# Software-pipelining the dense layers of one batch tile behind the transposes and Gram products of the next, with finer one-hot pick semaphores, weight loads moved to the sync queue and one field moved from one-hot to gather

A Trainium2 kernel in raw Bass, reviewed for correctness before it was run.

## The reference

~~~python
import numpy as np
import jax
import jax.numpy as jnp
def _softmax(x, axis=-1):
    return jax.nn.softmax(x, axis=axis)
def _gelu(x):
    return jax.nn.gelu(x, approximate=True)
def _silu(x):
    return jax.nn.silu(x)
def _sigmoid(x):
    return jax.nn.sigmoid(x)
def _layernorm(x, axis=-1, eps=1e-05):
    m = jnp.mean(x, axis=axis, keepdims=True)
    v = jnp.var(x, axis=axis, keepdims=True)
    return (x - m) / jnp.sqrt(v + eps)
def _scatter_add(tgt, idx, src, axis=0):
    return tgt.at[idx].add(src)
def _segment_sum(src, seg, n):
    return jax.ops.segment_sum(src, seg, n)
kernel_name = 'mk_dlrm_tower_d1_rec_r8_db43e5'
def setup_inputs(seed: int=0):
    np.random.seed(seed)
    _w = jnp.asarray
    def _rec_inputs():
        import jax
        import jax.numpy as jnp
        _tk = jax.random.key(seed)
        ids = jnp.stack([jax.random.randint(jax.random.fold_in(_tk, 200 + f), (512,), 0, v, jnp.int32) for f, v in enumerate([1000, 1250, 1250, 12500, 1000, 1250, 12500, 1000, 125000, 1250, 1250, 1000, 1000, 1000, 1250, 1000, 12500, 1000, 12500, 12500, 1250, 1250, 12500, 1000, 1250, 12500])], axis=1)
        tbl_0 = 0.05 * jax.random.normal(jax.random.fold_in(_tk, 500 + 0), (1000, 128), jnp.float32)
        tbl_1 = 0.05 * jax.random.normal(jax.random.fold_in(_tk, 500 + 1), (1250, 128), jnp.float32)
        tbl_2 = 0.05 * jax.random.normal(jax.random.fold_in(_tk, 500 + 2), (1250, 128), jnp.float32)
        tbl_3 = 0.05 * jax.random.normal(jax.random.fold_in(_tk, 500 + 3), (12500, 128), jnp.float32)
        tbl_4 = 0.05 * jax.random.normal(jax.random.fold_in(_tk, 500 + 4), (1000, 128), jnp.float32)
        tbl_5 = 0.05 * jax.random.normal(jax.random.fold_in(_tk, 500 + 5), (1250, 128), jnp.float32)
        tbl_6 = 0.05 * jax.random.normal(jax.random.fold_in(_tk, 500 + 6), (12500, 128), jnp.float32)
        tbl_7 = 0.05 * jax.random.normal(jax.random.fold_in(_tk, 500 + 7), (1000, 128), jnp.float32)
        tbl_8 = 0.05 * jax.random.normal(jax.random.fold_in(_tk, 500 + 8), (125000, 128), jnp.float32)
        tbl_9 = 0.05 * jax.random.normal(jax.random.fold_in(_tk, 500 + 9), (1250, 128), jnp.float32)
        tbl_10 = 0.05 * jax.random.normal(jax.random.fold_in(_tk, 500 + 10), (1250, 128), jnp.float32)
        tbl_11 = 0.05 * jax.random.normal(jax.random.fold_in(_tk, 500 + 11), (1000, 128), jnp.float32)
        tbl_12 = 0.05 * jax.random.normal(jax.random.fold_in(_tk, 500 + 12), (1000, 128), jnp.float32)
        tbl_13 = 0.05 * jax.random.normal(jax.random.fold_in(_tk, 500 + 13), (1000, 128), jnp.float32)
        tbl_14 = 0.05 * jax.random.normal(jax.random.fold_in(_tk, 500 + 14), (1250, 128), jnp.float32)
        tbl_15 = 0.05 * jax.random.normal(jax.random.fold_in(_tk, 500 + 15), (1000, 128), jnp.float32)
        tbl_16 = 0.05 * jax.random.normal(jax.random.fold_in(_tk, 500 + 16), (12500, 128), jnp.float32)
        tbl_17 = 0.05 * jax.random.normal(jax.random.fold_in(_tk, 500 + 17), (1000, 128), jnp.float32)
        tbl_18 = 0.05 * jax.random.normal(jax.random.fold_in(_tk, 500 + 18), (12500, 128), jnp.float32)
        tbl_19 = 0.05 * jax.random.normal(jax.random.fold_in(_tk, 500 + 19), (12500, 128), jnp.float32)
        tbl_20 = 0.05 * jax.random.normal(jax.random.fold_in(_tk, 500 + 20), (1250, 128), jnp.float32)
        tbl_21 = 0.05 * jax.random.normal(jax.random.fold_in(_tk, 500 + 21), (1250, 128), jnp.float32)
        tbl_22 = 0.05 * jax.random.normal(jax.random.fold_in(_tk, 500 + 22), (12500, 128), jnp.float32)
        tbl_23 = 0.05 * jax.random.normal(jax.random.fold_in(_tk, 500 + 23), (1000, 128), jnp.float32)
        tbl_24 = 0.05 * jax.random.normal(jax.random.fold_in(_tk, 500 + 24), (1250, 128), jnp.float32)
        tbl_25 = 0.05 * jax.random.normal(jax.random.fold_in(_tk, 500 + 25), (12500, 128), jnp.float32)
        _rk = jax.random.fold_in(_tk, 7)
        r_dense_x = -0.000514642 + 1.00011 * jax.random.normal(jax.random.fold_in(_rk, 101), (512, 128), jnp.float32)
        W_top1 = 0.0456912 * jax.random.normal(jax.random.fold_in(_tk, 801), (479, 512), jnp.float32)
        W_top2 = 0.0441942 * jax.random.normal(jax.random.fold_in(_tk, 802), (512, 256), jnp.float32)
        W_top3 = 0.0625 * jax.random.normal(jax.random.fold_in(_tk, 803), (256, 1), jnp.float32)
        b_top1 = jnp.zeros((512,), jnp.float32)
        b_top2 = jnp.zeros((256,), jnp.float32)
        return (r_dense_x, ids, tbl_0, tbl_1, tbl_2, tbl_3, tbl_4, tbl_5, tbl_6, tbl_7, tbl_8, tbl_9, tbl_10, tbl_11, tbl_12, tbl_13, tbl_14, tbl_15, tbl_16, tbl_17, tbl_18, tbl_19, tbl_20, tbl_21, tbl_22, tbl_23, tbl_24, tbl_25, W_top1, b_top1, W_top2, b_top2, W_top3)
    r_dense_x, ids, tbl_0, tbl_1, tbl_2, tbl_3, tbl_4, tbl_5, tbl_6, tbl_7, tbl_8, tbl_9, tbl_10, tbl_11, tbl_12, tbl_13, tbl_14, tbl_15, tbl_16, tbl_17, tbl_18, tbl_19, tbl_20, tbl_21, tbl_22, tbl_23, tbl_24, tbl_25, W_top1, b_top1, W_top2, b_top2, W_top3 = _rec_inputs()
    def _L0_rec_setup():
        import jax, jax.numpy as jnp
        import numpy as np
        F = 26
        D = 128
        B = 2048
        _TRIU_I, _TRIU_J = np.triu_indices(F + 1, k=1)
        _TRIU_I = jnp.asarray(_TRIU_I)
        _TRIU_J = jnp.asarray(_TRIU_J)
        key = jax.random.key(seed)
        k1, k2 = jax.random.split(key)
        sparse_x = jax.random.normal(k1, (B, F, D), dtype=jnp.float32)
        dense_x = jax.random.normal(k2, (B, D), dtype=jnp.float32)
        return {'sparse_x': sparse_x, 'dense_x': dense_x}
    _L0_rec_all = _L0_rec_setup()
    _L0_rec_in = {k: v for k, v in _L0_rec_all.items() if k in ()}
    del _L0_rec_all
    return {'r_dense_x': r_dense_x, 'ids': ids, 'tbl_0': tbl_0, 'tbl_1': tbl_1, 'tbl_2': tbl_2, 'tbl_3': tbl_3, 'tbl_4': tbl_4, 'tbl_5': tbl_5, 'tbl_6': tbl_6, 'tbl_7': tbl_7, 'tbl_8': tbl_8, 'tbl_9': tbl_9, 'tbl_10': tbl_10, 'tbl_11': tbl_11, 'tbl_12': tbl_12, 'tbl_13': tbl_13, 'tbl_14': tbl_14, 'tbl_15': tbl_15, 'tbl_16': tbl_16, 'tbl_17': tbl_17, 'tbl_18': tbl_18, 'tbl_19': tbl_19, 'tbl_20': tbl_20, 'tbl_21': tbl_21, 'tbl_22': tbl_22, 'tbl_23': tbl_23, 'tbl_24': tbl_24, 'tbl_25': tbl_25, 'W_top1': W_top1, 'b_top1': b_top1, 'W_top2': W_top2, 'b_top2': b_top2, 'W_top3': W_top3}
def reference(r_dense_x, ids, tbl_0, tbl_1, tbl_2, tbl_3, tbl_4, tbl_5, tbl_6, tbl_7, tbl_8, tbl_9, tbl_10, tbl_11, tbl_12, tbl_13, tbl_14, tbl_15, tbl_16, tbl_17, tbl_18, tbl_19, tbl_20, tbl_21, tbl_22, tbl_23, tbl_24, tbl_25, W_top1, b_top1, W_top2, b_top2, W_top3):
    import jax
    import jax.numpy as jnp
    def _L0_rec_ref(sparse_x, dense_x):
        import jax, jax.numpy as jnp
        import numpy as np
        F = 26
        D = 128
        B = 2048
        _TRIU_I, _TRIU_J = np.triu_indices(F + 1, k=1)
        _TRIU_I = jnp.asarray(_TRIU_I)
        _TRIU_J = jnp.asarray(_TRIU_J)
        combined = jnp.concatenate([sparse_x, dense_x[:, None, :]], axis=1)
        interact = jnp.einsum('bfd,bgd->bfg', combined, combined)
        return interact[:, _TRIU_I, _TRIU_J]
    e = jnp.stack([tbl_0[ids[:, 0]], tbl_1[ids[:, 1]], tbl_2[ids[:, 2]], tbl_3[ids[:, 3]], tbl_4[ids[:, 4]], tbl_5[ids[:, 5]], tbl_6[ids[:, 6]], tbl_7[ids[:, 7]], tbl_8[ids[:, 8]], tbl_9[ids[:, 9]], tbl_10[ids[:, 10]], tbl_11[ids[:, 11]], tbl_12[ids[:, 12]], tbl_13[ids[:, 13]], tbl_14[ids[:, 14]], tbl_15[ids[:, 15]], tbl_16[ids[:, 16]], tbl_17[ids[:, 17]], tbl_18[ids[:, 18]], tbl_19[ids[:, 19]], tbl_20[ids[:, 20]], tbl_21[ids[:, 21]], tbl_22[ids[:, 22]], tbl_23[ids[:, 23]], tbl_24[ids[:, 24]], tbl_25[ids[:, 25]]], axis=1)
    z = _L0_rec_ref(e, r_dense_x)
    z = z.reshape(z.shape[0], -1)
    h = jnp.concatenate([z, r_dense_x], axis=1)
    h = jnp.maximum(h @ W_top1 + b_top1, 0.0)
    h = jnp.maximum(h @ W_top2 + b_top2, 0.0)
    y = h @ W_top3
    return y
_drawn_inputs = setup_inputs
def setup_inputs(seed=0):
    import zlib
    import numpy as np
    out = dict(_drawn_inputs(seed))
    spreads = {'b_top1': (0.0, 0.1), 'b_top2': (0.0, 0.1)}
    factors = {}
    for name, (base, spread) in spreads.items():
        noise = np.random.default_rng([zlib.crc32(name.encode()), seed]).standard_normal(out[name].shape)
        drawn = base * np.exp(spread * noise) if base else spread * noise
        out[name] = jnp.asarray(drawn.astype(out[name].dtype))
    for name, factor in factors.items():
        out[name] = (out[name] * factor).astype(out[name].dtype)
    return out
~~~

## The kernel before

This version passed the check below.

~~~python
from contextlib import ExitStack
import numpy as np
import concourse.bass as bass
from concourse import mybir
P = 128
B = 512
D = 128
N_FIELDS = 26
N_SLOTS = 27
N1, N2 = 512, 256
TILES = B // P
Q = 4
G = P // Q
PAD = 32
ONEHOT = [0, 4, 7, 11, 12, 13]
OH_CHUNKS = 8
OH_K = 1000 // OH_CHUNKS
GATHERED = [f for f in range(N_FIELDS) if f not in ONEHOT]
NG = len(GATHERED)
NO = len(ONEHOT)
SLOT_FIELD = [N_FIELDS] + GATHERED + ONEHOT
NT = -(-(NG + 1) // 4)
NJ = N_SLOTS - 1
SETS = 4
SET_G = G // SETS
RECTS = [(1, 2)] + [(j, 3) for j in range(3, N_SLOTS, 3)]
NC = 3
def rect_at(r):
    return sum(nj * (j0 + nj - 1) for j0, nj in RECTS[:r])
N_PACKED = rect_at(len(RECTS))
assert N_PACKED <= NC * P
ACT_RECTS = [8, 7]
ALU = mybir.AluOpType
ACT = mybir.ActivationFunctionType
F32 = mybir.dt.float32
F16 = mybir.dt.float16
BF16 = mybir.dt.bfloat16
I32 = mybir.dt.int32
def tower(nc, dense, ids, ids_by_field, tables, w1_pairs, w1_dense, b1, w2, b2, w3, out):
    with ExitStack() as ctx:
        def sb(name, shape, dt=F32):
            return ctx.enter_context(nc.sbuf_tensor(name, shape, dt))
        def psum(name, shape):
            return ctx.enter_context(nc.psum_tensor(name, shape, F32))
        def sem(name):
            return ctx.enter_context(nc.semaphore(name))
        ids_sb = sb("ids_sb", [P, TILES, N_FIELDS], I32)
        dense_sb = sb("dense_sb", [P, TILES, D])
        rows = sb("rows", [P, TILES, NG, D])
        xt = sb("xt", [P, TILES, P, PAD])
        dense_t = sb("dense_t", [P, TILES, P])
        gram_sb = sb("gram_sb", [P, NJ, G])
        pairs = sb("pairs", [P, NJ, PAD])
        packed = sb("packed", [P, NC * P])
        pairs_t = sb("pairs_t", [P, NC, P])
        h1 = sb("h1", [P, N1 // P, P])
        h2 = sb("h2", [P, N2 // P, P])
        y_sb = sb("y_sb", [P, TILES])
        w1p_sb = sb("w1p_sb", [P, NC, N1])
        w1d_sb = sb("w1d_sb", [P, N1])
        w2_sb = sb("w2_sb", [P, N1 // P, N2])
        w3_sb = sb("w3_sb", [P, N2 // P])
        b1_sb = sb("b1_sb", [P, N1 // P])
        b2_sb = sb("b2_sb", [P, N2 // P])
        ident = sb("ident", [P, P])
        row_of = sb("row_of", [P, OH_CHUNKS], I32)
        row_f = sb("row_f", [P, OH_CHUNKS])
        id_rows = sb("id_rows", [P, NO, B], I32)
        id16 = sb("id16", [P, 2, B], F16)
        onehot = sb("onehot", [P, 2, OH_CHUNKS, B], BF16)
        table = sb("table", [P, 3, OH_CHUNKS, D])
        rest = sb("rest", [P, 2, OH_CHUNKS, D])
        low = sb("low", [P, 2, OH_CHUNKS, D], BF16)
        tr_ps = [psum(f"tr_ps{i}", [P, 4, P]) for i in range(2)]
        gram_ps = [psum(f"gram_ps{i}", [P, 2, 512]) for i in range(2)]
        act_ps = psum("act_ps", [P, 512])
        dve_ps = psum("dve_ps", [P, 512])
        pick_ps = [act_ps, dve_ps]
        ids_in = sem("ids_in")
        dense_in = sem("dense_in")
        weights_in = sem("weights_in")
        id_rows_in = sem("id_rows_in")
        table_in = [sem(f"table_in{i}") for i in range(3)]
        gathered = [[sem(f"gathered{t}_{n}") for n in range(NT)] for t in range(TILES)]
        ident_zero = sem("ident_zero")
        consts = sem("consts")
        row_ready = sem("row_ready")
        pad_zero = sem("pad_zero")
        id16_ready = sem("id16_ready")
        rest_ready = sem("rest_ready")
        picks_ready = sem("picks_ready")
        pick_done = sem("pick_done")
        pick_out = sem("pick_out")
        tr_ready = sem("tr_ready")
        tr_out_dve = sem("tr_out_dve")
        tr_out_act = sem("tr_out_act")
        gram_ready = sem("gram_ready")
        gram_out_dve = sem("gram_out_dve")
        gram_out_act = sem("gram_out_act")
        pairs_ready = sem("pairs_ready")
        packed_dve = sem("packed_dve")
        packed_act = sem("packed_act")
        back_ready = sem("back_ready")
        back_out_dve = sem("back_out_dve")
        back_out_act = sem("back_out_act")
        h1_ready = sem("h1_ready")
        h1_out_dve = sem("h1_out_dve")
        h1_out_act = sem("h1_out_act")
        h2_ready = sem("h2_ready")
        h2_out_dve = sem("h2_out_dve")
        h2_out_act = sem("h2_out_act")
        y_ready = sem("y_ready")
        y_out = sem("y_out")
        stored = sem("stored")
        block = ctx.enter_context(nc.Block())
        def bank_slots(n):
            return range(4 * n, min(4 * n + 4, NG + 1))
        def gram_block(s, q):
            return gram_sb[PAD * q:PAD * (q + 1), :, s * SET_G:(s + 1) * SET_G].rearrange("i j (b g) -> i j b g", b=2)
        def gram_block_ps(s, q):
            v = gram_ps[s % 2][PAD * q:PAD * (q + 1), :, 0:4 * Q * NJ].rearrange("i b (g n) -> i b g n", g=4)
            return v[:, :, :, q * NJ:(q + 1) * NJ].rearrange("i b g j -> i j b g")
        def high_half(ap):
            v = ap.bitcast(BF16)
            return v.rearrange("p c (d h) -> p c d h", h=2)[:, :, :, 1]
        def group_order(bank, w):
            return bank[:, 0:w, :].rearrange("d s (q g) -> d g q s", q=Q)
        def tile_slots(t, n):
            w = len(bank_slots(n))
            return xt[:, t, :, 4 * n:4 * n + w].rearrange("d (g q) s -> d g q s", q=Q)
        def rect(r):
            j0, nj = RECTS[r]
            ni = j0 + nj - 1
            to = packed[:, rect_at(r):rect_at(r) + nj * ni].rearrange("p (j i) -> p j i", j=nj)
            return to, pairs[:, j0 - 1:j0 - 1 + nj, 0:ni]
        @block.sync
        def _(sp):
            sp.dma_start(ids_sb[:], ids.rearrange("(p t) f -> p t f", t=TILES)).then_inc(ids_in, 16)
            for o in range(NO):
                if o == 0:
                    sp.dma_start(id_rows[0:OH_K], ids_by_field.rearrange("(a o) b -> a o b", a=1)
                                 .to_broadcast([OH_K, NO, B])).then_inc(id_rows_in, 16)
                if o >= 3:
                    sp.wait_ge(pick_done, o - 2)
                sp.dma_start(table[0:OH_K, o % 3], tables[ONEHOT[o]].rearrange("(p c) d -> p c d", c=OH_CHUNKS)
                             ).then_inc(table_in[o % 3], 16)
                if o == 0:
                    sp.dma_start(dense_sb[:], dense.rearrange("(p t) d -> p t d", t=TILES)).then_inc(dense_in, 16)
            sp.wait_ge(y_out, TILES)
            sp.dma_start(out.rearrange("(p t) o -> p (t o)", t=TILES), y_sb[:]).then_inc(stored, 16)
            sp.wait_ge(stored, 16)
        @block.gpsimd
        def _(pool):
            pool.memset(ident[:], 0.0).then_inc(ident_zero, 1)
            pool.iota(row_of[:], pattern=[[1, OH_CHUNKS]], base=0, channel_multiplier=OH_CHUNKS).then_inc(row_ready, 1)
            pool.wait_ge(ident_zero, 1)
            pool.affine_select(out=ident[:], in_=ident[:], compare_op=ALU.not_equal, fill=1.0, base=0,
                               pattern=[[-1, P]], channel_multiplier=1).then_inc(consts, 1)
            pool.wait_ge(ids_in, 16)
            for t in range(TILES):
                for s in range(1, NG + 1):
                    f = SLOT_FIELD[s]
                    pool.indirect_dma_start(rows[:, t, s - 1, :], None, tables[f],
                                            bass.IndirectOffsetOnAxis(ids_sb[:, t, f:f + 1], 0)
                                            ).then_inc(gathered[t][s // 4], 16)
        @block.scalar
        def _(act):
            act.dma_start(w1p_sb[:], w1_pairs).then_inc(weights_in, 16)
            act.dma_start(w1d_sb[:], w1_dense).then_inc(weights_in, 16)
            act.dma_start(w2_sb[:], w2.rearrange("(c k) n -> k c n", k=P)).then_inc(weights_in, 16)
            act.dma_start(w3_sb[:], w3).then_inc(weights_in, 16)
            act.dma_start(b1_sb[:], b1).then_inc(weights_in, 16)
            act.dma_start(b2_sb[:], b2).then_inc(weights_in, 16)
            for o in range(NO):
                act.wait_ge(pick_done, o + 1)
                act.activation(xt[:, :, :, NG + 1 + o], pick_ps[o % 2][:].rearrange("d (t p) -> d t p", t=TILES),
                               ACT.Copy).then_inc(pick_out, 1)
            act.wait_ge(weights_in, 96)
            with act.Fori(0, TILES) as t:
                for n in range(1, NT, 2):
                    w = len(bank_slots(n))
                    act.wait_ge(tr_ready, t * NT + (n + 1))
                    act.activation(tile_slots(t, n), group_order(tr_ps[1], w), ACT.Copy).then_inc(tr_out_act, 1)
                act.wait_ge(pairs_ready, t + 1)
                for s in range(SETS):
                    act.wait_ge(gram_ready, t * SETS + (s + 1))
                    for q in (0, 1):
                        last = act.activation(gram_block(s, q), gram_block_ps(s, q), ACT.Copy)
                    last.then_inc(gram_out_act, 1)
                act.wait_ge(pairs_ready, t + 2)
                for r in ACT_RECTS:
                    last = act.activation(*rect(r), ACT.Copy)
                last.then_inc(packed_act, 1)
                act.wait_ge(back_ready, t + 1)
                act.activation(pairs_t[:, 0, :], act_ps[:, 0:P], ACT.Copy).then_inc(back_out_act, 1)
                act.wait_ge(h1_ready, t + 1)
                for m in (0, 1):
                    last = act.activation(h1[:, m, :], act_ps[:, m * P:(m + 1) * P], ACT.Relu, bias=b1_sb[:, m:m + 1])
                last.then_inc(h1_out_act, 1)
                act.wait_ge(h2_ready, t + 1)
                act.activation(h2[:, 0, :], act_ps[:, 0:P], ACT.Relu, bias=b2_sb[:, 0:1]).then_inc(h2_out_act, 1)
        @block.vector
        def _(dve):
            dve.memset(xt[:, :, :, N_SLOTS:PAD].rearrange("d t p s -> d (t p) s"), 0.0).then_inc(pad_zero, 1)
            dve.memset(packed[:, N_PACKED:], 0.0).then_inc(pairs_ready, 1)
            dve.wait_ge(row_ready, 1)
            dve.tensor_copy(row_f[:], row_of[:]).then_inc(row_ready, 1)
            dve.wait_ge(row_ready, 2)
            dve.wait_ge(id_rows_in, 16)
            for o in range(NO):
                b = o % 2
                if o >= 2:
                    dve.wait_ge(pick_done, o - 1)
                dve.tensor_copy(id16[0:OH_K, b], id_rows[0:OH_K, o]).then_inc(id16_ready, 1)
                dve.wait_ge(table_in[o % 3], 16 * (o // 3 + 1))
                dve.tensor_tensor(rest[0:OH_K, b], table[0:OH_K, o % 3], high_half(table[0:OH_K, o % 3]),
                                  ALU.subtract).then_inc(rest_ready, 1)
                dve.wait_ge(id16_ready, o + 1)
                for c in range(OH_CHUNKS):
                    dve.tensor_scalar(onehot[0:OH_K, b, c], id16[0:OH_K, b], row_f[0:OH_K, c:c + 1], None,
                                      ALU.is_equal)
                dve.wait_ge(rest_ready, o + 1)
                dve.tensor_tensor(low[0:OH_K, b], rest[0:OH_K, b], high_half(rest[0:OH_K, b]),
                                  ALU.subtract).then_inc(picks_ready, 1)
            dve.wait_ge(weights_in, 96)
            with dve.Fori(0, TILES) as t:
                for n in range(0, NT, 2):
                    w = len(bank_slots(n))
                    dve.wait_ge(tr_ready, t * NT + (n + 1))
                    if n == 0:
                        dve.tensor_copy(dense_t[:, t, :], tr_ps[0][:, 0, :])
                    dve.tensor_copy(tile_slots(t, n), group_order(tr_ps[0], w)).then_inc(tr_out_dve, 1)
                for s in range(SETS):
                    dve.wait_ge(gram_ready, t * SETS + (s + 1))
                    for q in (2, 3):
                        last = dve.tensor_copy(gram_block(s, q), gram_block_ps(s, q))
                    last.then_inc(gram_out_dve, 1)
                dve.wait_ge(gram_out_act, t * SETS + SETS)
                dve.wait_ge(gram_out_dve, t * SETS + SETS)
                dve.transpose(pairs[:].rearrange("p j i -> p (j i)"), gram_sb[:].rearrange("p j g -> p (j g)")
                              ).then_inc(pairs_ready, 1)
                dve.wait_ge(pairs_ready, t + 2)
                for r in range(len(RECTS)):
                    if r not in ACT_RECTS:
                        last = dve.tensor_copy(*rect(r))
                last.then_inc(packed_dve, 1)
                dve.wait_ge(back_ready, t + 1)
                dve.tensor_copy(pairs_t[:, 1:NC, :], dve_ps[:, 0:(NC - 1) * P]).then_inc(back_out_dve, 1)
                dve.wait_ge(h1_ready, t + 1)
                for m in (2, 3):
                    last = dve.tensor_scalar(h1[:, m, :], dve_ps[:, (m - 2) * P:(m - 1) * P], b1_sb[:, m:m + 1], 0.0,
                                             ALU.add, ALU.max)
                last.then_inc(h1_out_dve, 1)
                dve.wait_ge(h2_ready, t + 1)
                dve.tensor_scalar(h2[:, 1, :], dve_ps[:, 0:P], b2_sb[:, 1:2], 0.0,
                                  ALU.add, ALU.max).then_inc(h2_out_dve, 1)
                dve.wait_ge(y_ready, t + 1)
                dve.tensor_copy(y_sb[:, bass.ds(t, 1)], dve_ps[:, 0:1]).then_inc(y_out, 1)
        @block.tensor
        def _(pe):
            for o in range(NO):
                b = o % 2
                pe.wait_ge(picks_ready, o + 1)
                if o >= 2:
                    pe.wait_ge(pick_out, o - 1)
                for c in range(OH_CHUNKS):
                    parts = (high_half(table[0:OH_K, o % 3]), high_half(rest[0:OH_K, b]), low[0:OH_K, b])
                    for k, part in enumerate(parts):
                        last = pe.matmul(pick_ps[b][:], part[:, c, :], onehot[0:OH_K, b, c, :],
                                         start=(c == 0 and k == 0), stop=(c == OH_CHUNKS - 1 and k == 2))
                last.then_inc(pick_done, 1)
            pe.wait_ge(consts, 1)
            pe.wait_ge(dense_in, 16)
            for t in range(TILES):
                for n in range(NT):
                    pe.wait_ge(gathered[t][n], 16 * len([s for s in bank_slots(n) if s]))
                    before = t * ((NT + 1) // 2) + n // 2 if n % 2 == 0 else t * (NT // 2) + n // 2
                    if before:
                        pe.wait_ge(tr_out_dve if n % 2 == 0 else tr_out_act, before)
                    for s in bank_slots(n):
                        src = rows[:, t, s - 1, :] if s else dense_sb[:, t, :]
                        last = pe.transpose(tr_ps[n % 2][:, s % 4, :], src, ident[:])
                    last.then_inc(tr_ready, 1)
                pe.wait_ge(tr_out_dve, (t + 1) * ((NT + 1) // 2))
                pe.wait_ge(tr_out_act, (t + 1) * (NT // 2))
                if t == 0:
                    pe.wait_ge(pad_zero, 1)
                    pe.wait_ge(pick_out, NO)
                for s in range(SETS):
                    n = t * SETS + s
                    if n >= 2:
                        pe.wait_ge(gram_out_act, n - 1)
                        pe.wait_ge(gram_out_dve, n - 1)
                    for k in range(SET_G):
                        g = s * SET_G + k
                        group = xt[:, t, Q * g:Q * (g + 1), :]
                        last = pe.matmul(gram_ps[s % 2][:, k // 4, (k % 4) * Q * NJ:(k % 4 + 1) * Q * NJ],
                                         group, group[:, :, 1:N_SLOTS], start=True, stop=True)
                    last.then_inc(gram_ready, 1)
                pe.wait_ge(packed_act, t + 1)
                pe.wait_ge(packed_dve, t + 1)
                for c in range(NC):
                    last = pe.transpose(dve_ps[:, (c - 1) * P:c * P] if c else act_ps[:, 0:P], packed[:, c * P:(c + 1) * P], ident[:])
                last.then_inc(back_ready, 1)
                pe.wait_ge(back_out_act, t + 1)
                pe.wait_ge(back_out_dve, t + 1)
                if t == 0:
                    pe.wait_ge(weights_in, 96)
                for m in range(N1 // P):
                    dst = (act_ps if m < 2 else dve_ps)[:, m % 2 * P:(m % 2 + 1) * P]
                    pe.matmul(dst, w1d_sb[:, m * P:(m + 1) * P], dense_t[:, t, :], start=True, stop=False)
                    for c in range(NC):
                        last = pe.matmul(dst, w1p_sb[:, c, m * P:(m + 1) * P], pairs_t[:, c, :],
                                         start=False, stop=(c == NC - 1))
                last.then_inc(h1_ready, 1)
                pe.wait_ge(h1_out_act, t + 1)
                pe.wait_ge(h1_out_dve, t + 1)
                for m in range(N2 // P):
                    for c in range(N1 // P):
                        last = pe.matmul((act_ps, dve_ps)[m][:, 0:P], w2_sb[:, c, m * P:(m + 1) * P], h1[:, c, :],
                                         start=(c == 0), stop=(c == N1 // P - 1))
                last.then_inc(h2_ready, 1)
                pe.wait_ge(h2_out_act, t + 1)
                pe.wait_ge(h2_out_dve, t + 1)
                for c in range(N2 // P):
                    last = pe.matmul(dve_ps[:, 0:1], h2[:, c, :], w3_sb[:, c:c + 1], start=(c == 0),
                                     stop=(c == N2 // P - 1))
                last.then_inc(y_ready, 1)
def pair_row(i, j):
    a, b = sorted((SLOT_FIELD[i], SLOT_FIELD[j]))
    return a * (2 * N_SLOTS - a - 1) // 2 + (b - a - 1)
def kernel(**inputs):
    import concourse.bacc as bacc
    from concourse.bass_utils import run_bass_kernel_spmd as run
    a = {k: np.ascontiguousarray(v) for k, v in inputs.items()}
    w1 = a["W_top1"]
    n_pairs = N_SLOTS * (N_SLOTS - 1) // 2
    w1_pairs = np.zeros((P, NC, N1), w1.dtype)
    for r, (j0, nj) in enumerate(RECTS):
        for j in range(j0, j0 + nj):
            for i in range(j):
                c, k = divmod(rect_at(r) + (j - j0) * (j0 + nj - 1) + i, P)
                w1_pairs[k, c] = w1[pair_row(i, j)]
    laid = {
        "dense": a["r_dense_x"],
        "ids": a["ids"],
        "ids_by_field": np.ascontiguousarray(
            a["ids"].reshape(Q, G, TILES, N_FIELDS).transpose(3, 2, 1, 0).reshape(N_FIELDS, B)[ONEHOT]),
        "w1_pairs": w1_pairs,
        "w1_dense": np.ascontiguousarray(w1[n_pairs:]),
        "b1": np.ascontiguousarray(a["b_top1"].reshape(N1 // P, P).T),
        "w2": a["W_top2"],
        "b2": np.ascontiguousarray(a["b_top2"].reshape(N2 // P, P).T),
        "w3": np.ascontiguousarray(a["W_top3"].reshape(N2 // P, P).T),
    }
    for f in range(N_FIELDS):
        laid[f"table{f}"] = a[f"tbl_{f}"]
    nc = bacc.Bacc("TRN2", target_bir_lowering=False, num_devices=1)
    ap = {k: nc.dram_tensor(k, v.shape, mybir.dt.from_np(v.dtype), kind="ExternalInput").ap() for k, v in laid.items()}
    out = nc.dram_tensor("y", (B, 1), F32, kind="ExternalOutput").ap()
    tower(nc, ap["dense"], ap["ids"], ap["ids_by_field"], [ap[f"table{f}"] for f in range(N_FIELDS)],
          ap["w1_pairs"], ap["w1_dense"], ap["b1"], ap["w2"], ap["b2"], ap["w3"], out)
    return run(nc, [laid], core_ids=[0]).results[0]["y"]
~~~

## The change

The change keeps TensorE busy by delaying the three dense layers of tile t-1 into step t. They are interleaved with tile t's transposes (EARLY and LATE banks) and its Gram sets, and ScalarE and VectorE run a peeled first step, a loop from 1, and an epilogue. The packed pairs are transposed back through the `tr_ps` banks, so the dense part of the first layer can be accumulated in `act_ps`/`dve_ps` beforehand. The one-hot picks start part by part as the one-hot, rest and low operands become ready. Field 13 moves to the gathers, and the weight loads move to the sync queue behind the first tables.

~~~diff
--- before.py
+++ after.py
@@ -11,16 +11,20 @@
 TILES = B // P
 Q = 4
 G = P // Q
 PAD = 32
-ONEHOT = [0, 4, 7, 11, 12, 13]
+ONEHOT = [0, 4, 7, 11, 12]
 OH_CHUNKS = 8
 OH_K = 1000 // OH_CHUNKS
 GATHERED = [f for f in range(N_FIELDS) if f not in ONEHOT]
 NG = len(GATHERED)
 NO = len(ONEHOT)
 SLOT_FIELD = [N_FIELDS] + GATHERED + ONEHOT
 NT = -(-(NG + 1) // 4)
+TR_OUT = [(NT + 1) // 2, NT // 2]
+EARLY, LATE = range(NT - 2), range(NT - 2, NT)
+TABLES = 3
+WEIGHTS = 6 * 16
 NJ = N_SLOTS - 1
 SETS = 4
 SET_G = G // SETS
 RECTS = [(1, 2)] + [(j, 3) for j in range(3, N_SLOTS, 3)]
@@ -67,9 +71,9 @@
         row_f = sb("row_f", [P, OH_CHUNKS])
         id_rows = sb("id_rows", [P, NO, B], I32)
         id16 = sb("id16", [P, 2, B], F16)
         onehot = sb("onehot", [P, 2, OH_CHUNKS, B], BF16)
-        table = sb("table", [P, 3, OH_CHUNKS, D])
+        table = sb("table", [P, TABLES, OH_CHUNKS, D])
         rest = sb("rest", [P, 2, OH_CHUNKS, D])
         low = sb("low", [P, 2, OH_CHUNKS, D], BF16)
         tr_ps = [psum(f"tr_ps{i}", [P, 4, P]) for i in range(2)]
         gram_ps = [psum(f"gram_ps{i}", [P, 2, 512]) for i in range(2)]
@@ -78,18 +82,19 @@
         pick_ps = [act_ps, dve_ps]
         ids_in = sem("ids_in")
         dense_in = sem("dense_in")
         weights_in = sem("weights_in")
-        id_rows_in = sem("id_rows_in")
-        table_in = [sem(f"table_in{i}") for i in range(3)]
+        id_row_in = [sem(f"id_row_in{o}") for o in range(NO)]
+        table_in = [sem(f"table_in{i}") for i in range(TABLES)]
         gathered = [[sem(f"gathered{t}_{n}") for n in range(NT)] for t in range(TILES)]
         ident_zero = sem("ident_zero")
-        consts = sem("consts")
+        ident_ready = sem("ident_ready")
         row_ready = sem("row_ready")
         pad_zero = sem("pad_zero")
         id16_ready = sem("id16_ready")
         rest_ready = sem("rest_ready")
-        picks_ready = sem("picks_ready")
+        onehot_ready = sem("onehot_ready")
+        low_ready = sem("low_ready")
         pick_done = sem("pick_done")
         pick_out = sem("pick_out")
         tr_ready = sem("tr_ready")
         tr_out_dve = sem("tr_out_dve")
@@ -136,17 +141,21 @@
         @block.sync
         def _(sp):
             sp.dma_start(ids_sb[:], ids.rearrange("(p t) f -> p t f", t=TILES)).then_inc(ids_in, 16)
             for o in range(NO):
-                if o == 0:
-                    sp.dma_start(id_rows[0:OH_K], ids_by_field.rearrange("(a o) b -> a o b", a=1)
-                                 .to_broadcast([OH_K, NO, B])).then_inc(id_rows_in, 16)
-                if o >= 3:
-                    sp.wait_ge(pick_done, o - 2)
-                sp.dma_start(table[0:OH_K, o % 3], tables[ONEHOT[o]].rearrange("(p c) d -> p c d", c=OH_CHUNKS)
-                             ).then_inc(table_in[o % 3], 16)
-                if o == 0:
+                sp.dma_start(id_rows[0:OH_K, o], ids_by_field[o:o + 1].to_broadcast([OH_K, B])).then_inc(id_row_in[o], 16)
+                if o >= TABLES:
+                    sp.wait_ge(pick_done, o - TABLES + 1)
+                sp.dma_start(table[0:OH_K, o % TABLES], tables[ONEHOT[o]].rearrange("(p c) d -> p c d", c=OH_CHUNKS)
+                             ).then_inc(table_in[o % TABLES], 16)
+                if o == TABLES - 1:
                     sp.dma_start(dense_sb[:], dense.rearrange("(p t) d -> p t d", t=TILES)).then_inc(dense_in, 16)
+                    sp.dma_start(w1p_sb[:], w1_pairs).then_inc(weights_in, 16)
+                    sp.dma_start(w1d_sb[:], w1_dense).then_inc(weights_in, 16)
+                    sp.dma_start(w2_sb[:], w2.rearrange("(c k) n -> k c n", k=P)).then_inc(weights_in, 16)
+                    sp.dma_start(w3_sb[:], w3).then_inc(weights_in, 16)
+                    sp.dma_start(b1_sb[:], b1).then_inc(weights_in, 16)
+                    sp.dma_start(b2_sb[:], b2).then_inc(weights_in, 16)
             sp.wait_ge(y_out, TILES)
             sp.dma_start(out.rearrange("(p t) o -> p (t o)", t=TILES), y_sb[:]).then_inc(stored, 16)
             sp.wait_ge(stored, 16)
         @block.gpsimd
@@ -154,9 +163,9 @@
             pool.memset(ident[:], 0.0).then_inc(ident_zero, 1)
             pool.iota(row_of[:], pattern=[[1, OH_CHUNKS]], base=0, channel_multiplier=OH_CHUNKS).then_inc(row_ready, 1)
             pool.wait_ge(ident_zero, 1)
             pool.affine_select(out=ident[:], in_=ident[:], compare_op=ALU.not_equal, fill=1.0, base=0,
-                               pattern=[[-1, P]], channel_multiplier=1).then_inc(consts, 1)
+                               pattern=[[-1, P]], channel_multiplier=1).then_inc(ident_ready, 1)
             pool.wait_ge(ids_in, 16)
             for t in range(TILES):
                 for s in range(1, NG + 1):
                     f = SLOT_FIELD[s]
@@ -164,78 +173,117 @@
                                             bass.IndirectOffsetOnAxis(ids_sb[:, t, f:f + 1], 0)
                                             ).then_inc(gathered[t][s // 4], 16)
         @block.scalar
         def _(act):
-            act.dma_start(w1p_sb[:], w1_pairs).then_inc(weights_in, 16)
-            act.dma_start(w1d_sb[:], w1_dense).then_inc(weights_in, 16)
-            act.dma_start(w2_sb[:], w2.rearrange("(c k) n -> k c n", k=P)).then_inc(weights_in, 16)
-            act.dma_start(w3_sb[:], w3).then_inc(weights_in, 16)
-            act.dma_start(b1_sb[:], b1).then_inc(weights_in, 16)
-            act.dma_start(b2_sb[:], b2).then_inc(weights_in, 16)
             for o in range(NO):
                 act.wait_ge(pick_done, o + 1)
                 act.activation(xt[:, :, :, NG + 1 + o], pick_ps[o % 2][:].rearrange("d (t p) -> d t p", t=TILES),
                                ACT.Copy).then_inc(pick_out, 1)
-            act.wait_ge(weights_in, 96)
-            with act.Fori(0, TILES) as t:
-                for n in range(1, NT, 2):
-                    w = len(bank_slots(n))
-                    act.wait_ge(tr_ready, t * NT + (n + 1))
-                    act.activation(tile_slots(t, n), group_order(tr_ps[1], w), ACT.Copy).then_inc(tr_out_act, 1)
-                act.wait_ge(pairs_ready, t + 1)
-                for s in range(SETS):
+            act.wait_ge(weights_in, WEIGHTS)
+            def transposed(t, banks):
+                for n in banks:
+                    if n % 2 == 1:
+                        act.wait_ge(tr_ready, t * NT + (n + 1))
+                        act.activation(tile_slots(t, n), group_order(tr_ps[1], len(bank_slots(n))), ACT.Copy
+                                       ).then_inc(tr_out_act, 1)
+            def gram(t, sets):
+                for s in sets:
                     act.wait_ge(gram_ready, t * SETS + (s + 1))
                     for q in (0, 1):
                         last = act.activation(gram_block(s, q), gram_block_ps(s, q), ACT.Copy)
                     last.then_inc(gram_out_act, 1)
+            def first_layer(n):
+                act.wait_ge(back_ready, n)
+                act.activation(pairs_t[:, 0, :], tr_ps[1][:, 0, :], ACT.Copy).then_inc(back_out_act, 1)
+                act.wait_ge(h1_ready, n)
+                for m in (0, 1):
+                    last = act.activation(h1[:, m, :], act_ps[:, m * P:(m + 1) * P], ACT.Relu, bias=b1_sb[:, m:m + 1])
+                last.then_inc(h1_out_act, 1)
+            def second_layer(n):
+                act.wait_ge(h2_ready, n)
+                act.activation(h2[:, 0, :], act_ps[:, 0:P], ACT.Relu, bias=b2_sb[:, 0:1]).then_inc(h2_out_act, 1)
+            def step(t, first):
+                transposed(t, EARLY)
+                if not first:
+                    first_layer(t)
+                transposed(t, LATE)
+                act.wait_ge(pairs_ready, t + 1)
+                gram(t, (0, 1))
+                if not first:
+                    second_layer(t)
+                gram(t, (2, 3))
                 act.wait_ge(pairs_ready, t + 2)
                 for r in ACT_RECTS:
                     last = act.activation(*rect(r), ACT.Copy)
                 last.then_inc(packed_act, 1)
-                act.wait_ge(back_ready, t + 1)
-                act.activation(pairs_t[:, 0, :], act_ps[:, 0:P], ACT.Copy).then_inc(back_out_act, 1)
-                act.wait_ge(h1_ready, t + 1)
-                for m in (0, 1):
-                    last = act.activation(h1[:, m, :], act_ps[:, m * P:(m + 1) * P], ACT.Relu, bias=b1_sb[:, m:m + 1])
-                last.then_inc(h1_out_act, 1)
-                act.wait_ge(h2_ready, t + 1)
-                act.activation(h2[:, 0, :], act_ps[:, 0:P], ACT.Relu, bias=b2_sb[:, 0:1]).then_inc(h2_out_act, 1)
+            step(0, True)
+            with act.Fori(1, TILES) as t:
+                step(t, False)
+            first_layer(TILES)
+            second_layer(TILES)
         @block.vector
         def _(dve):
             dve.memset(xt[:, :, :, N_SLOTS:PAD].rearrange("d t p s -> d (t p) s"), 0.0).then_inc(pad_zero, 1)
             dve.memset(packed[:, N_PACKED:], 0.0).then_inc(pairs_ready, 1)
             dve.wait_ge(row_ready, 1)
             dve.tensor_copy(row_f[:], row_of[:]).then_inc(row_ready, 1)
             dve.wait_ge(row_ready, 2)
-            dve.wait_ge(id_rows_in, 16)
             for o in range(NO):
                 b = o % 2
+                dve.wait_ge(id_row_in[o], 16)
                 if o >= 2:
                     dve.wait_ge(pick_done, o - 1)
                 dve.tensor_copy(id16[0:OH_K, b], id_rows[0:OH_K, o]).then_inc(id16_ready, 1)
-                dve.wait_ge(table_in[o % 3], 16 * (o // 3 + 1))
-                dve.tensor_tensor(rest[0:OH_K, b], table[0:OH_K, o % 3], high_half(table[0:OH_K, o % 3]),
-                                  ALU.subtract).then_inc(rest_ready, 1)
                 dve.wait_ge(id16_ready, o + 1)
                 for c in range(OH_CHUNKS):
-                    dve.tensor_scalar(onehot[0:OH_K, b, c], id16[0:OH_K, b], row_f[0:OH_K, c:c + 1], None,
-                                      ALU.is_equal)
+                    last = dve.tensor_scalar(onehot[0:OH_K, b, c], id16[0:OH_K, b], row_f[0:OH_K, c:c + 1], None,
+                                             ALU.is_equal)
+                last.then_inc(onehot_ready, 1)
+                dve.wait_ge(table_in[o % TABLES], 16 * (o // TABLES + 1))
+                dve.tensor_tensor(rest[0:OH_K, b], table[0:OH_K, o % TABLES], high_half(table[0:OH_K, o % TABLES]),
+                                  ALU.subtract).then_inc(rest_ready, 1)
                 dve.wait_ge(rest_ready, o + 1)
                 dve.tensor_tensor(low[0:OH_K, b], rest[0:OH_K, b], high_half(rest[0:OH_K, b]),
-                                  ALU.subtract).then_inc(picks_ready, 1)
-            dve.wait_ge(weights_in, 96)
-            with dve.Fori(0, TILES) as t:
-                for n in range(0, NT, 2):
-                    w = len(bank_slots(n))
-                    dve.wait_ge(tr_ready, t * NT + (n + 1))
-                    if n == 0:
-                        dve.tensor_copy(dense_t[:, t, :], tr_ps[0][:, 0, :])
-                    dve.tensor_copy(tile_slots(t, n), group_order(tr_ps[0], w)).then_inc(tr_out_dve, 1)
-                for s in range(SETS):
+                                  ALU.subtract).then_inc(low_ready, 1)
+            dve.wait_ge(weights_in, WEIGHTS)
+            def transposed(t, banks):
+                for n in banks:
+                    if n % 2 == 0:
+                        dve.wait_ge(tr_ready, t * NT + (n + 1))
+                        if n == 0:
+                            dve.tensor_copy(dense_t[:, t, :], tr_ps[0][:, 0, :])
+                        dve.tensor_copy(tile_slots(t, n), group_order(tr_ps[0], len(bank_slots(n)))
+                                        ).then_inc(tr_out_dve, 1)
+            def gram(t, sets):
+                for s in sets:
                     dve.wait_ge(gram_ready, t * SETS + (s + 1))
                     for q in (2, 3):
                         last = dve.tensor_copy(gram_block(s, q), gram_block_ps(s, q))
                     last.then_inc(gram_out_dve, 1)
+            def first_layer(n):
+                dve.wait_ge(back_ready, n)
+                dve.tensor_copy(pairs_t[:, 1:NC, :], tr_ps[0][:, 0:NC - 1, :]).then_inc(back_out_dve, 1)
+                dve.wait_ge(h1_ready, n)
+                for m in (2, 3):
+                    last = dve.tensor_scalar(h1[:, m, :], dve_ps[:, (m - 2) * P:(m - 1) * P], b1_sb[:, m:m + 1], 0.0,
+                                             ALU.add, ALU.max)
+                last.then_inc(h1_out_dve, 1)
+            def second_layer(n):
+                dve.wait_ge(h2_ready, n)
+                dve.tensor_scalar(h2[:, 1, :], dve_ps[:, 0:P], b2_sb[:, 1:2], 0.0,
+                                  ALU.add, ALU.max).then_inc(h2_out_dve, 1)
+            def third_layer(n):
+                dve.wait_ge(y_ready, n)
+                dve.tensor_copy(y_sb[:, bass.ds(n - 1, 1)], dve_ps[:, 0:1]).then_inc(y_out, 1)
+            def step(t, first):
+                transposed(t, EARLY)
+                if not first:
+                    first_layer(t)
+                transposed(t, LATE)
+                gram(t, (0, 1))
+                if not first:
+                    second_layer(t)
+                gram(t, (2, 3))
                 dve.wait_ge(gram_out_act, t * SETS + SETS)
                 dve.wait_ge(gram_out_dve, t * SETS + SETS)
                 dve.transpose(pairs[:].rearrange("p j i -> p (j i)"), gram_sb[:].rearrange("p j g -> p (j g)")
                               ).then_inc(pairs_ready, 1)
@@ -243,51 +291,46 @@
                 for r in range(len(RECTS)):
                     if r not in ACT_RECTS:
                         last = dve.tensor_copy(*rect(r))
                 last.then_inc(packed_dve, 1)
-                dve.wait_ge(back_ready, t + 1)
-                dve.tensor_copy(pairs_t[:, 1:NC, :], dve_ps[:, 0:(NC - 1) * P]).then_inc(back_out_dve, 1)
-                dve.wait_ge(h1_ready, t + 1)
-                for m in (2, 3):
-                    last = dve.tensor_scalar(h1[:, m, :], dve_ps[:, (m - 2) * P:(m - 1) * P], b1_sb[:, m:m + 1], 0.0,
-                                             ALU.add, ALU.max)
-                last.then_inc(h1_out_dve, 1)
-                dve.wait_ge(h2_ready, t + 1)
-                dve.tensor_scalar(h2[:, 1, :], dve_ps[:, 0:P], b2_sb[:, 1:2], 0.0,
-                                  ALU.add, ALU.max).then_inc(h2_out_dve, 1)
-                dve.wait_ge(y_ready, t + 1)
-                dve.tensor_copy(y_sb[:, bass.ds(t, 1)], dve_ps[:, 0:1]).then_inc(y_out, 1)
+                if not first:
+                    third_layer(t)
+            step(0, True)
+            with dve.Fori(1, TILES) as t:
+                step(t, False)
+            first_layer(TILES)
+            second_layer(TILES)
+            third_layer(TILES)
         @block.tensor
         def _(pe):
             for o in range(NO):
                 b = o % 2
-                pe.wait_ge(picks_ready, o + 1)
                 if o >= 2:
                     pe.wait_ge(pick_out, o - 1)
-                for c in range(OH_CHUNKS):
-                    parts = (high_half(table[0:OH_K, o % 3]), high_half(rest[0:OH_K, b]), low[0:OH_K, b])
-                    for k, part in enumerate(parts):
+                parts = (high_half(table[0:OH_K, o % TABLES]), high_half(rest[0:OH_K, b]), low[0:OH_K, b])
+                for k, part in enumerate(parts):
+                    if k == 0:
+                        pe.wait_ge(table_in[o % TABLES], 16 * (o // TABLES + 1))
+                    pe.wait_ge((onehot_ready, rest_ready, low_ready)[k], o + 1)
+                    for c in range(OH_CHUNKS):
                         last = pe.matmul(pick_ps[b][:], part[:, c, :], onehot[0:OH_K, b, c, :],
                                          start=(c == 0 and k == 0), stop=(c == OH_CHUNKS - 1 and k == 2))
                 last.then_inc(pick_done, 1)
-            pe.wait_ge(consts, 1)
+            pe.wait_ge(ident_ready, 1)
             pe.wait_ge(dense_in, 16)
-            for t in range(TILES):
-                for n in range(NT):
+            def transposes(t, banks):
+                for n in banks:
                     pe.wait_ge(gathered[t][n], 16 * len([s for s in bank_slots(n) if s]))
-                    before = t * ((NT + 1) // 2) + n // 2 if n % 2 == 0 else t * (NT // 2) + n // 2
+                    out_of = (tr_out_dve, tr_out_act)[n % 2]
+                    before = t * TR_OUT[n % 2] + n // 2
                     if before:
-                        pe.wait_ge(tr_out_dve if n % 2 == 0 else tr_out_act, before)
+                        pe.wait_ge(out_of, before)
                     for s in bank_slots(n):
                         src = rows[:, t, s - 1, :] if s else dense_sb[:, t, :]
                         last = pe.transpose(tr_ps[n % 2][:, s % 4, :], src, ident[:])
                     last.then_inc(tr_ready, 1)
-                pe.wait_ge(tr_out_dve, (t + 1) * ((NT + 1) // 2))
-                pe.wait_ge(tr_out_act, (t + 1) * (NT // 2))
-                if t == 0:
-                    pe.wait_ge(pad_zero, 1)
-                    pe.wait_ge(pick_out, NO)
-                for s in range(SETS):
+            def gram(t, sets):
+                for s in sets:
                     n = t * SETS + s
                     if n >= 2:
                         pe.wait_ge(gram_out_act, n - 1)
                         pe.wait_ge(gram_out_dve, n - 1)
@@ -296,37 +339,67 @@
                         group = xt[:, t, Q * g:Q * (g + 1), :]
                         last = pe.matmul(gram_ps[s % 2][:, k // 4, (k % 4) * Q * NJ:(k % 4 + 1) * Q * NJ],
                                          group, group[:, :, 1:N_SLOTS], start=True, stop=True)
                     last.then_inc(gram_ready, 1)
+            def first_layer(t, early):
+                if t:
+                    pe.wait_ge(y_out, t)
+                for m in range(N1 // P):
+                    pe.matmul(layer_ps(m), w1d_sb[:, m * P:(m + 1) * P], dense_t[:, t, :], start=(m % 2 == 0),
+                              stop=False, skip_group_check=True)
                 pe.wait_ge(packed_act, t + 1)
                 pe.wait_ge(packed_dve, t + 1)
+                pe.wait_ge(tr_out_dve, (t + 1) * TR_OUT[0] + len([n for n in early if n % 2 == 0]))
+                pe.wait_ge(tr_out_act, (t + 1) * TR_OUT[1] + len([n for n in early if n % 2 == 1]))
                 for c in range(NC):
-                    last = pe.transpose(dve_ps[:, (c - 1) * P:c * P] if c else act_ps[:, 0:P], packed[:, c * P:(c + 1) * P], ident[:])
+                    last = pe.transpose(tr_ps[0][:, c - 1, :] if c else tr_ps[1][:, 0, :],
+                                        packed[:, c * P:(c + 1) * P], ident[:])
                 last.then_inc(back_ready, 1)
                 pe.wait_ge(back_out_act, t + 1)
                 pe.wait_ge(back_out_dve, t + 1)
-                if t == 0:
-                    pe.wait_ge(weights_in, 96)
                 for m in range(N1 // P):
-                    dst = (act_ps if m < 2 else dve_ps)[:, m % 2 * P:(m % 2 + 1) * P]
-                    pe.matmul(dst, w1d_sb[:, m * P:(m + 1) * P], dense_t[:, t, :], start=True, stop=False)
                     for c in range(NC):
-                        last = pe.matmul(dst, w1p_sb[:, c, m * P:(m + 1) * P], pairs_t[:, c, :],
-                                         start=False, stop=(c == NC - 1))
+                        last = pe.matmul(layer_ps(m), w1p_sb[:, c, m * P:(m + 1) * P], pairs_t[:, c, :],
+                                         start=False, stop=(c == NC - 1), skip_group_check=True)
                 last.then_inc(h1_ready, 1)
+            def layer_ps(m):
+                return (act_ps if m < 2 else dve_ps)[:, m % 2 * P:(m % 2 + 1) * P]
+            def second_layer(t):
                 pe.wait_ge(h1_out_act, t + 1)
                 pe.wait_ge(h1_out_dve, t + 1)
                 for m in range(N2 // P):
                     for c in range(N1 // P):
                         last = pe.matmul((act_ps, dve_ps)[m][:, 0:P], w2_sb[:, c, m * P:(m + 1) * P], h1[:, c, :],
                                          start=(c == 0), stop=(c == N1 // P - 1))
                 last.then_inc(h2_ready, 1)
+            def third_layer(t):
                 pe.wait_ge(h2_out_act, t + 1)
                 pe.wait_ge(h2_out_dve, t + 1)
                 for c in range(N2 // P):
                     last = pe.matmul(dve_ps[:, 0:1], h2[:, c, :], w3_sb[:, c:c + 1], start=(c == 0),
                                      stop=(c == N2 // P - 1))
                 last.then_inc(y_ready, 1)
+            for t in range(TILES):
+                transposes(t, EARLY)
+                if t == 1:
+                    pe.wait_ge(weights_in, WEIGHTS)
+                if t:
+                    first_layer(t - 1, EARLY)
+                transposes(t, LATE)
+                pe.wait_ge(tr_out_dve, (t + 1) * TR_OUT[0])
+                pe.wait_ge(tr_out_act, (t + 1) * TR_OUT[1])
+                if t == 0:
+                    pe.wait_ge(pad_zero, 1)
+                    pe.wait_ge(pick_out, NO)
+                gram(t, (0, 1))
+                if t:
+                    second_layer(t - 1)
+                gram(t, (2, 3))
+                if t:
+                    third_layer(t - 1)
+            first_layer(TILES - 1, [])
+            second_layer(TILES - 1)
+            third_layer(TILES - 1)
 def pair_row(i, j):
     a, b = sorted((SLOT_FIELD[i], SLOT_FIELD[j]))
     return a * (2 * N_SLOTS - a - 1) // 2 + (b - a - 1)
 def kernel(**inputs):
~~~

## The check

The check is the build for the chip, then a run in the instruction-level simulator with its race detector on. The run must end, and the outputs must be finite and agree with the reference within bounds. The ways it can end:

A. it passes
B. a data race: two accesses to the same memory (SBUF, PSUM or DRAM) that nothing orders, a PSUM bank conflict among them
C. a semaphore race: a wait that different increments can meet, or an increment or clear that is not ordered with a wait and can change what the wait sees
D. deadlock or hang: instructions wait on each other for ever, whether the build finds the cycle, the simulator stops, or the run times out
E. NaN or inf turns up in an output or on the way
F. wrong values: finite, but they differ from the reference by more than the check allows
G. a read of memory that was never written or still holds another tile's data, or an access out of bounds
H. the build refuses the kernel: no space, an operand or instruction that the hardware rules do not allow, or a check of the builder such as low-precision accumulation
I. the chip stops the program with an error

## The review, before the run

Constants: NO=5, NG=21, NT=6, TR_OUT=[3,3], EARLY = banks 0–3, LATE = banks 4–5. Bank 5 now holds slots 20 and 21, so PE waits for 32 on `gathered[t][5]`, which gets two gathers. Picks fill `xt` slots 22–26 and the memset fills 27–31, so every slot is written.

**Least trusted: first-layer accumulation.** All four dense matmuls are issued before any pair matmul, with `start=(m % 2 == 0)`. Per the Trainium skill's PSUM page, a starting matmul clears the written-bits of its whole 2 KiB bank in the quadrants it writes.
- `act_ps` and `dve_ps` are one bank each and all 128 partitions are written.
- m=0 clears `act_ps`, and m=1 finds clear bits and overwrites the stale picks or older layers. m=2 and m=3 do the same in `dve_ps`.
- The pair matmuls use `start=False` and add. A start on m=1 would have destroyed m=0's dense part, and there is none.
- The back transposes in between go to the `tr_ps` banks, so they do not disturb these bits.
- `skip_group_check=True` covers the two open groups per bank.

**Reuse of `act_ps`/`dve_ps`.**
- Before tile 0, `pe.wait_ge(pick_out, NO)` closes the pick reads.
- For later tiles, the h2 reads are closed by the `h2_out_*` waits in `third_layer`. The y read is closed by `pe.wait_ge(y_out, t)`.
- `second_layer` waits on both `h1_out_*` before overwriting.

**Reuse of `tr_ps`.**
- At step t, `first_layer(t-1, EARLY)` waits for both `tr_out_*` at 3t+2. That is exactly two EARLY banks per engine, all read out.
- LATE transposes come after PE's waits on `back_out_act` and `back_out_dve`, so the back copies are finished.
- The epilogue uses `[]` and waits for 12, the final count.
- `tr_ps[0]` is read only by VectorE and `tr_ps[1]` only by ScalarE.

**Counts.**
- `tr_ready` is 6 per tile, and waits are t*6+n+1. Back transposes use `back_ready`, so they do not disturb it.
- In loop trip t=1..3, `first_layer(t)`, `second_layer(t)` and `third_layer(t)` wait for value t, which PE posts for tile t-1. The epilogue waits for 4.
- `y_sb` columns are `n - 1` = 0..2 in the loop, then 3. `y_out` ends at 4, which the store awaits.

**Deadlock.** PE order at step t is EARLY, first layer, LATE, Gram 0–1, second layer, Gram 2–3, third layer. ScalarE and VectorE follow the same order.
- PE's Gram set 4t+2 needs 4t+1 sets out, which both engines give before they wait on `h2_ready`.
- VectorE's y copy ends its step, and PE posts `y_ready` before needing step t+1 outputs.
- `packed_* >= t` is posted at the end of step t-1.

**SBUF reuse.**
- `packed` and `pairs` are rewritten in step t only after the `back_ready` t wait. PE posts that after both `packed_*` waits and its own reads of `packed`.
- `pairs_t`, `h1` and `h2` are rewritten only after a later PE count that follows their readers.
- `gram_sb` is guarded by `pairs_ready` t+1 on ScalarE, and on VectorE by its own wait for `pairs_ready` t+1 at the end of step t-1, after the transpose.
- `dense_t` for tile t-1 is covered by `tr_out_dve` at 3t.

**Picks.**
- PE waits for `table_in`, then `onehot_ready`, `rest_ready` and `low_ready` as each part needs them.
- Start falls on k=0,c=0 and stop on k=2,c=7, which are first and last in the new order.
- Table slot 0 is reloaded for o=3 after `pick_done` 1. That follows both the PE and VectorE waits at 16, so 16 and 32 cannot be confused.
- Each id row has its own semaphore.

**DMAs.** Six weight loads share `weights_in`, and every waiter wants 96, the total. They are queued at o=2, before any SP wait. PE waits for them at t==1, before the first weight is used.

**Space.** SBUF is about 192,000 bytes per partition, under about 208 KiB. PSUM is 8 banks. There are roughly 67 semaphores.

**Numerics.** The exact three-way bf16 split is unchanged. `pair_row` follows `SLOT_FIELD`, so moving field 13 also permutes the weights.

The small residual doubts are the builder's handling of `bass.ds(n - 1, 1)` with a loop value, and the group check.

Chances: A 88%, B 3%, C 2%, D 2%, E 0.5%, F 2%, G 0.5%, H 1.5%, I 0.5%.

Forecast: A

## The result

The version passed the check.

## Which parts matter

Each of these was run through the same check:

- the change without its part at lines 168 to 201 (from `act.dma_start(w1p_sb[:], w1_pairs).then_inc(weights_in, 16)`) of the kernel before: failed with a data race ("RaceCondition: Single-core race (core 0) / WRITE(w1p_sb) without proper synchronization with prior op WRITE(w1p_sb) that updates weights_in to 16, but this WRITE only waited on weights_in >= 0. Both are SDMA packets (numbered per (queue, engine) ring, over the whole run, in the order their producers registered them): prior is packets on HWDGE queue of Activation (qActDynamicHW) engines 0,1,2,3,4,5,6,7,8,9,10,11,12,13,14,15 (#0 on engine 0); current is packets on HWDGE queue of SP (qSPDynamicHW) engines 0,1,2,3,4,5,6,7,8,9,10,11,12,13,14,15 (#8 on engine ")

## Why

The change keeps two batch tiles in flight over eight full PSUM banks, so it depends on the start flags, the bank reuse and the counts.

**Start flags in `act_ps` and `dve_ps`.** All four dense matmuls of `first_layer` run before any pair matmul, with `start=(m % 2 == 0)`.
- The Trainium skill's page "PSUM — Partial Sum Buffer" says a starting matmul clears the written-bits, not the data, of its whole bank in the quadrants it writes.
- m=0 clears `act_ps` and m=2 clears `dve_ps`. m=1 and m=3 then overwrite stale columns, and the pair matmuls with `start=False` add.
- In the kernel before, each group finished before the next began, so `start=True` on every m was harmless. Keeping it here would let m=1 clear m=0's bits. The first pair matmul of m=0 would then replace the dense part, giving finite wrong values (not run).

**The same banks across layers.** `pe.wait_ge(y_out, t)` orders the last y copy before the next dense matmuls. The `h1_out_*` waits in `second_layer` and the `h2_out_*` waits in `third_layer` order the other reads. For tile 0, `pe.wait_ge(pick_out, NO)` covers the pick reads.

**The `tr_ps` banks.** These now also carry the back transposes.
- During step t, `first_layer(t - 1, EARLY)` waits for both `tr_out_*` semaphores at 3t+2: three copies per engine for each earlier tile, and two EARLY copies of tile t.
- The LATE transposes follow the waits on `back_out_act` and `back_out_dve`, so they cannot overwrite pairs still being copied.
- Waiting for 3t+3 instead would deadlock (not run). PE would stand before the back transposes. VectorE's bank 4 copy comes after its `first_layer(t)`, which waits for `back_ready`, posted only after PE's wait.
- The epilogue passes `[]` and waits for 12, the total for four tiles of three copies.

**SBUF reuse.** From tile 1 on, `packed` and `pairs` for tile t are written after ScalarE and VectorE have waited for `back_ready` at t. PE posts that after waiting for `packed_act` and `packed_dve` at t and after reading `packed`. ScalarE's writes to `gram_sb` wait for `pairs_ready` at t+1: one memset increment and t transposes.

**Loop offsets.** In trips 1 to 3, ScalarE and VectorE wait for layer count t while PE posts for tile t-1. The epilogue uses `TILES`. `y_sb[:, bass.ds(n - 1, 1)]` fills columns 0 to 2 and then 3, and `y_out` ends at 4.

**Picks.** PE waits separately on `onehot_ready`, `rest_ready` and `low_ready`, and on `table_in` for the first part. `pick_done` still comes after all three parts, so it still guards reuse of the table, one-hot, rest and low buffers. The start at c=0, k=0 and the stop at c=7, k=2 remain first and last in the new order.

**Weights.** Six loads raise `weights_in` to 96, the value every waiter uses. The run without the ScalarE part kept the old ScalarE loads beside the new SP loads, and failed with two unordered writes of `w1p_sb`. So, with nothing ordering the two sets of loads, the ScalarE ones have to go once SP issues them.

**Not settled.** That run also put back the old ScalarE loop, and it stopped at the double write. It therefore says nothing about the pipelining, the start flags or the counts. Those rest on reading the code and on the pass of the whole change.

## On a chip

No hardware run is shown, so whether the interleaving shortens the kernel is open, and nothing shown settles it. The start-flag scheme agrees with the bank-wide clearing that the Trainium skill's page "PSUM — Partial Sum Buffer" reports as measured on trn2, so its correctness there rests on that page and the code.

## The review in hindsight

The forecast was right. The deciding step was the least-trusted place: the review applied the bank-wide clear to `start=(m % 2 == 0)` and noted "A start on m=1 would have destroyed m=0's dense part, and there is none." Working out the 3t+2 wait and following the engine orders closed the deadlock question with numbers.

One gap is small. On the weights, the review counts "Six weight loads share `weights_in`, and every waiter wants 96, the total." It does not say that this needs the six `act.dma_start` lines gone from the ScalarE block. The diff shows those lines removed, so the conclusion stands. That pairing is the one dependence that a run with a part left out tested, and it failed as a data race.

The doubts left about `bass.ds(n - 1, 1)` and the group check were answered only by the pass.

## What to carry to other kernels

When accumulation groups that used to run one after another become open together in a PSUM bank, recheck every start flag: a starting matmul clears the written-bits of the whole bank in its quadrants, so of groups open together in the same bank and quadrants, only the first matmul issued may start, and the groups must use disjoint columns. When layers are delayed by one loop trip, recount each wait for the first trip, a middle trip and the epilogue, and place each waiter and poster in code order. When DMA loads move to another queue, check that the old issue is gone: here, leaving both in place was a data race on the destination.
